# A change to a kernel

A Trainium2 kernel in raw Bass. Each change is traced through the code before it is run; then its result is given, and at the end why.

## The inputs

From the reference program:

~~~python
kernel_name = 'mk_flamingo_gated_d2_seqx_r4_65f1d5'
~~~

The reference program's inputs, by name, type and shape:

~~~text
x: float32 [16, 256, 256]
ctx_2048: float32 [16, 256, 512]
mask_BxS2_if0: int32 [16, 256]
g_xattn: float32 [2]
g_ffn: float32 [2]
L0_xattn_Wq: float32 [256, 1024]
L0_xattn_Wkv: float32 [512, 2048]
L0_xattn_null_kv: float32 [2, 64]
L0_xattn_Wout: float32 [1024, 256]
L0_xattn_ln_scale: float32 [256]
L0_xattn_ln_bias: float32 [256]
L0_ffn_w1: float32 [1024, 256]
L0_ffn_b1: float32 [1024]
L0_ffn_w2: float32 [256, 1024]
L0_ffn_b2: float32 [256]
L1_xattn_W_in: float32 [256, 256]
L1_xattn_b_in: float32 [256]
L1_xattn_g_res: float32 [256]
L1_xattn_g_init: float32 [512]
L1_ffn_router_scale: float32 [256]
L1_ffn_router_w: float32 [256, 8]
L1_ffn_gating_w: float32 [8, 2, 512, 256]
L1_ffn_linear_w: float32 [8, 512, 256]
L1_ffn_per_expert_scale: float32 [8]
~~~

## The kernel

This version passes the check below. Parts that the changes do not touch are left out, as marked.

~~~python
import numpy as np
import concourse.bass as bass
from concourse import mybir
from contextlib import ExitStack
FP32 = mybir.dt.float32
FP16 = mybir.dt.float16
FP8 = mybir.dt.float8e4
I32 = mybir.dt.int32
U32 = mybir.dt.uint32
ALU = mybir.AluOpType
ACT = mybir.ActivationFunctionType
AX = mybir.AxisListType
P = 128
NB, NTOK, D = 16, 256, 256
CTX = 512
HEADS, DH = 16, 64
INNER = HEADS * DH
HID0 = 4 * D
E, HID, TOPK = 8, 512, 2
TT = NTOK // P
KD, KC, KF, KH0 = D // P, CTX // P, INNER // P, HID0 // P
PAIRS = HEADS // 2
NTOKENS = NB * NTOK
WS = 64.0
SM = DH ** -0.5
LOGP = np.float32(-0.001)
DT = float(-np.log(-np.expm1(LOGP)))
BCOEF = float(np.exp(LOGP))
EXPERT_ROWS = NTOKENS
N_TILES = NTOKENS * TOPK // P + E
TABLE_COLS = ((E - 1) * EXPERT_ROWS + N_TILES * P + P - 1) // P
# ... lines 32 to 46 stand in the diff
    def __init__(self, half, par):
        self.half, self.par = half, par
# ... lines 49 to 53 left out
class WorkBanks:
# ... lines 55 to 57 left out
        self.full = [list(c) for c in self.count]
# ... lines 59 to 61 left out
    def units(self, parts, base):
        at, local, pos = {}, [[0] * NWORK, [0] * NWORK], 0
        for name, halved, part in UNITS:
# ... lines 65 to 83 left out
        self.full = self.count
# ... lines 85 to 87 left out
        self.base = self.count if isinstance(step, int) else self.full + (step - 1) * self.per
# ... lines 89 to 97 left out
def at_least(eng, sem, value):
    if not (isinstance(value, int) and value <= 0):
        eng.wait_ge(sem, value)
# ... lines 101 to 103 left out
    one = view[bass.ds(n, 1)]
    return one.rearrange("o p a b -> (o p) a b") if len(one.shape) == 4 else one.rearrange("o p a -> (o p) a")
def pick1(i):
    return slice(i, i + 1) if isinstance(i, int) else bass.ds(i, 1)
VECTOR_STEPS = 55
POOL_STEPS = 19
def build(nc, x, ctx, lens, g_xattn, g_ffn, Wq, Wkv, null_kv, Wout, ln_scale, ln_bias, w1, b1, w2, b2,
          W_in, b_in, g_res, g_init, router_scale, router_w, gating_w, linear_w, expert_scale, out):
    es = ExitStack()
    with es:
        phase = [es]
        def sb(name, shape, dt=FP32):
# ... lines 116 to 130 left out
        before = sb("before", [P, P], FP16)
# ... lines 132 to 152 left out
        Wqh, Wql = sb("Wqh", [P, KD, INNER], FP16), sb("Wql", [P, KD, INNER], FP16)
        Wkh, Wkl = sb("Wkh", [P, KC, 2 * INNER], FP16), sb("Wkl", [P, KC, 2 * INNER], FP16)
        Woh, Wol = sb("Woh", [P, KF, D], FP16), sb("Wol", [P, KF, D], FP16)
        W1h, W1l = sb("W1h", [P, KD, HID0], FP16), sb("W1l", [P, KD, HID0], FP16)
# ... lines 157 to 161 left out
        b1c = sb("b1c", [P, KH0])
# ... lines 163 to 167 left out
        bidx = sb("bidx", [P, 2, NB])
        cx = [sb(f"cx{i}", [P, TT, CTX]) for i in range(2)]
# ... lines 170 to 195 left out
        xn = sb("xn", [P, TT, D])
        xTh, xTl = sb("xTh", [P, KD, NTOK], FP16), sb("xTl", [P, KD, NTOK], FP16)
        cTh, cTl = sb("cTh", [P, KC, NTOK], FP16), sb("cTl", [P, KC, NTOK], FP16)
        qh = [sb(f"qh{i}", [P, KF, NTOK], FP16) for i in range(2)]
        ql = [sb(f"ql{i}", [P, KF, NTOK], FP16) for i in range(2)]
        kh = [sb(f"kh{i}", [P, KF, NTOK], FP16) for i in range(2)]
        kl = [sb(f"kl{i}", [P, KF, NTOK], FP16) for i in range(2)]
        vh = [sb(f"vh{i}", [P, TT, INNER], FP16) for i in range(2)]
        vl = [sb(f"vl{i}", [P, TT, INNER], FP16) for i in range(2)]
# ... lines 205 to 209 left out
        prob = sb("prob", [P, 2, TT, NTOK])
        mx = sb("mx", [P, 2, TT])
        nm = sb("nm", [P, 2, TT])
        rs = sb("rs", [P, 2, TT])
        d0 = sb("d0", [P, 2, TT])
        p0 = sb("p0", [P, 2, TT])
# ... lines 216 to 218 left out
        p0T = sb("p0T", [HEADS, NTOK])
        pTh, pTl = sb("pTh", [P, 2, 2, NTOK], FP16), sb("pTl", [P, 2, 2, NTOK], FP16)
# ... lines 221 to 223 left out
        x1Th, x1Tl = sb("x1Th", [P, KD, NTOK], FP16), sb("x1Tl", [P, KD, NTOK], FP16)
        hq = sb("hq", [P, KH0, NTOK], FP8)
        x2 = sb("x2", [P, TT, D])
        xh = sb("xh", [P, TT, D])
        xhTh, xhTl = sb("xhTh", [P, KD, NTOK], FP16), sb("xhTl", [P, KD, NTOK], FP16)
        onehot = sb("onehot", [P, 2, NTOK], FP16)
        bnd = sb("bnd", [P, NTOK])
        bcur = sb("bcur", [P, 2, 1])
        bcur2 = sb("bcur2", [P, 2])
        cum = sb("cum", [P, NTOK])
        arg = sb("arg", [P, 2, NTOK])
        dec = sb("dec", [P, 2, NTOK])
        x3 = sb("x3", [P, TT, D])
        x4 = sb("x4", [P, TT, D])
        x4T = sb("x4T", [P, KD, NTOK])
        st = {n: sb("st_" + n, [P, TT, 6]) for n in ("ln1", "lno", "ln2", "ln3", "ln4")}
        mv = {n: sb("mv_" + n, [P, TT, 2]) for n in st}
        rstd = {n: sb("rstd_" + n, [P, TT]) for n in st}
# ... lines 242 to 257 left out
        dl = sb("dl", [P, TT, 1])
        wk = sb("wk", [P, TT, TOPK])
# ... lines 260 to 263 left out
        gsp = sb("gsp", [P, 2, KD, HID], FP16)
# ... lines 265 to 280 left out
        S = [pb("S0"), pb("S1")]
        T = [pb("T0"), pb("T1")]
        O = pb("O")
        W = [pb(f"W{i}") for i in range(NWORK)]
# ... lines 285 to 301 left out
        full = [sem(f"work_full{k}") for k in range(NWORK)]
        half = [sem(f"work_high{k}") for k in range(NWORK)]
        free = [sem(f"work_free{k}") for k in range(NWORK)]
# ... lines 305 to 309 left out
        s_nrm = {n: sem("norm_" + n) for n in ("ln1", "ln2", "ln3", "ln4")}
        s_sim = [sem("scores0"), sem("scores1")]
        s_max = [sem("max0"), sem("max1")]
        s_exp = [sem("exp0"), sem("exp1")]
        s_d0 = sem("null_arg")
        s_p0 = sem("null_exp")
        s_prob = sem("prob_normed")
        s_pT = [sem("probT0"), sem("probT1")]
        s_pTh = [sem("probT_high0"), sem("probT_high1")]
        s_pTl = [sem("probT_low0"), sem("probT_low1")]
        s_pv = sem("attn_out")
        s_oh = sem("attn_high")
        s_ol = sem("attn_low")
# ... lines 323 to 330 left out
        s_argm = sem("decay_arg")
        s_dec = sem("decay_exp")
# ... lines 333 to 335 left out
        s_dl = sem("logit_gap")
        s_e1 = sem("second_exp")
        s_rec = sem("records_ready")
        s_scat = [sem(f"records_out{i}") for i in range(TT * TOPK)]
        s_x3o, s_x4o = sem("x3_out"), sem("x4_out")
        s_lsp = sem("linear_split")
        s_go, s_lo = sem("gating_out"), sem("linear_out")
        s_bcur = sem("boundaries_picked")
# ... lines 344 to 347 left out
        s_xp, s_xgh, s_xgl = sem("rows_T"), sem("rows_T_high"), sem("rows_T_low")
# ... lines 349 to 401 left out
        def wait_apart(eng, sem, value):
            if isinstance(value, int):
                at_least(eng, sem, value)
            else:
                value = eng.compute_val(value)
                eng.wait_ge(s_init, 1)
                eng.wait_ge(sem, value)
# ... lines 409 to 492 left out
            def link(ins):
                made[0] += 1
                ins.then_inc(s_made, 1)
                pool.wait_ge(s_made, made[0])
# ... lines 497 to 527 left out
                def link(ins):
                    n = own.add()
                    ins.then_inc(s_pool, 1)
                    wait_apart(pool, s_pool, n)
# ... lines 532 to 610 left out
        def _(act):
            A = nc.scalar.activation
# ... lines 613 to 617 left out
            def natural_out(dst, unit, scale=1.0, **form):
                act.wait_ge(s_upe, unit)
                A(dst, banks_of[unit][:, :], ACT.Copy, scale=scale, **form).then_inc(s_uact, 1)
# ... lines 621 to 636 left out
            act.wait_ge(s_init, 1)
            work = WorkBanks()
# ... lines 639 to 648 stand in the diff
                    A(dst, W[k][:, :], ACT.Copy, scale=scale).then_inc(half[k], 1)
# ... lines 650 to 736 stand in the diff
                act.wait_ge(s_scat[c], 16 * NB)
            def table_in(i, r):
                at = act.value_load(row0[0:1, pick1(i)], min_val=0, max_val=TABLE_ROWS - P)
                act.dma_start(trow[r][:, :], table_d[bass.ds(at, P), :]).then_inc(s_tab[r], 16)
            def x_high(i, r):
                act.wait_ge(s_xp, i + 1)
                A(xgh[r % 2][:, :, :].rearrange("p a b -> p (a b)"), XP[:, 0:D], ACT.Copy).then_inc(s_xgh, 1)
            def tile(i, quarter, r, front, back):
# ... lines 745 to 748 left out
                if back:
                    act.wait_ge(s_ap, i)
                    at_least(act, s_lin, i - 1)
                    A(aH[:, :], AP_[:, :], ACT.Copy).then_inc(s_ah, 1)
                if front:
                    act.wait_ge(s_g0, i + 1)
                    at_least(act, s_act, i)
                    A(gel[:, :], G0[:, :], ACT.Gelu_apprx_tanh, scale=1 / WS).then_inc(s_gel, 1)
# ... lines 757 to 763 left out
        def _(pe):
# ... lines 765 to 769 left out
            def tr(o, src, n=P):
                return nc.tensor.transpose(o, src, ident[0:n, 0:n])
# ... lines 772 to 782 left out
            def w2_unit(unit, m):
                for c in range(4):
                    ins = tr(banks_of[unit][:, c * P:(c + 1) * P],
                             w2s[:, c % 2, (2 * m + c // 2) * P:(2 * m + c // 2 + 1) * P])
                ins.then_inc(s_upe, 1)
# ... lines 788 to 811 left out
            def step(i, parts):
                work.begin(i.n, parts)
                nxt, post = i.shift(1), i.shift(-1)
                N_, B_ = nxt.par, i.par
                def bank(name, m=0):
                    k, nfull, _ = work.at[name][m]
                    at_least(pe, free[k], nfull - 1)
                    return W[k], full[k]
                def evicted(name, m=0):
                    k, nfull, _ = work.at[name][m]
                    pe.wait_ge(free[k], nfull)
# ... lines 823 to 835 left out
                def prob_T(j):
                    pe.wait_ge(s_prob, i.n * 8 + j + 1)
                    for h in range(2):
                        at_least(pe, s_pTl[h], i.n * 8 + j)
                        for t in range(TT):
                            for kt in range(2):
                                ins = tr(T[h][:, kt * NTOK + t * P:kt * NTOK + (t + 1) * P],
                                         prob[:, h, t, kt * P:(kt + 1) * P])
                        ins.then_inc(s_pT[h], 1)
                def values(j):
                    if j % 2 == 0:
                        at_least(pe, s_ol, i.n * 4 + j // 2)
                    for h in range(2):
                        pe.wait_ge(s_pTl[h], i.n * 8 + j + 1)
# ... lines 850 to 858 left out
                    ins.then_inc(s_pv, 1)
                def p0T_unit():
                    o, s = bank("p0T")
# ... lines 862 to 876 stand in the diff
                    for k in range(KD):
                        for t in range(TT):
                            ins = tr(o[:, k * NTOK + t * P:k * NTOK + (t + 1) * P], src[:, t, k * P:(k + 1) * P])
                    ins.then_inc(s, 1)
                def columns(name, m, wh, wl, kk, xh_, xl_, off=0):
                    o, s = bank(name, m)
                    for f in range(2):
                        c = slice(off + (2 * m + f) * P, off + (2 * m + f + 1) * P)
                        for k in range(kk):
# ... lines 886 to 891 stand in the diff
                    o, s = bank("v", m)
                    tok = slice((m // 2) * P, (m // 2 + 1) * P)
                    c = slice(INNER + (m % 2) * 512, INNER + (m % 2 + 1) * 512)
                    for k in range(KC):
                        ins = mm3(o[:, :], cTh[:, k, tok], cTl[:, k, tok], Wkh[:, k, c], Wkl[:, k, c],
                                  k == 0, k == KC - 1)
                    ins.then_inc(s, 1)
# ... lines 899 to 916 left out
                def w2_unit():
                    for k, nfull, _ in work.at["w1"]:
                        wait_apart(pe, free[k], nfull)
                    k, nfull, _ = work.at["w2"][0]
# ... lines 921 to 927 left out
                def count_unit():
                    pe.wait_ge(s_hot, post.n + 1)
                    o, s = bank("count")
                    M(o[:, 0:NTOK], ones16[:, :], onehot[:, 0, :], start=True, stop=False)
                    M(o[:, 0:NTOK], ones16[:, :], onehot[:, 1, :], start=False, stop=True).then_inc(s, 1)
                def win_unit():
# ... lines 934 to 951 left out
                def logits_unit():
                    evicted("x4T")
                    o, s = bank("logits")
                    for t in range(TT):
                        for k in range(KD):
                            ins = M(o[:, t * E:(t + 1) * E], x4T[:, k, t * P:(t + 1) * P], rw[:, k, :],
                                    start=(k == 0), stop=(k == KD - 1))
                    ins.then_inc(s, 1)
                def rank_unit():
                    pe.wait_ge(s_ms, post.n + 1)
                    o, s = bank("rank")
                    M(o[:, 0:E], before[:, :], msel[:, 0, :], start=True, stop=True)
                    M(o[:, E:2 * E], before[:, :], msel[:, 1, :], start=True, stop=False)
# ... lines 965 to 1040 stand in the diff
                pe.wait_ge(s_xg[r], 16 * (quarter + 1))
                at_least(pe, s_xgl, i)
                for k in range(KD):
# ... lines 1044 to 1085 left out
        def _(dve):
            V = nc.vector
            made = [0]
            def link(ins):
                made[0] += 1
                ins.then_inc(s_madev, 1)
                dve.wait_ge(s_madev, made[0])
# ... lines 1093 to 1115 left out
            def low(n):
                dve.wait_ge(s_high, n + 1)
                V.scalar_tensor_tensor(chunks[n][2], stg[n % 2], WS, chunks[n][1], ALU.mult, ALU.subtract)\
                    .then_inc(s_stage, 1)
# ... lines 1120 to 1148 left out
            work = WorkBanks()
            def step(i, parts):
                own.begin(i.n)
                work.begin(i.n, parts)
                nxt, post = i.shift(1), i.shift(-1)
# ... lines 1154 to 1156 left out
                def link(ins):
                    dve.wait_ge(s_step, done(ins))
                def low(name, m, dst, hi, scale=1.0):
                    k, _, nhalf = work.at[name][m]
                    dve.wait_ge(half[k], nhalf)
                    V.scalar_tensor_tensor(dst, W[k][:, :], scale, hi, ALU.mult, ALU.subtract).then_inc(free[k], 1)
                def flat(ap):
                    return ap.rearrange("p a b -> p (a b)")
# ... lines 1165 to 1171 left out
                def normed(name, b, dst, src, scale):
                    dve.wait_ge(s_rstd[name], b.n + 1)
                    for t in range(TT):
                        ins = V.tensor_scalar(dst[:, t, :], src[t], mv[name][:, t, 0:1], scale[:, t:t + 1],
                                              ALU.subtract, ALU.mult)
                    return ins
                def tiles(buf):
                    return [buf[:, t, :] for t in range(TT)]
                def attn_low(m):
# ... lines 1181 to 1187 stand in the diff
                        V.scalar_tensor_tensor(nm[:, h, :], mx[:, h, :], -SM, ns0[i.par][:, :, 2 * j + h],
                                               ALU.mult, ALU.min).then_inc(s_max[h], 1)
                    for h in range(2):
                        dve.wait_ge(s_max[h], i.n * 8 + j + 1)
# ... lines 1192 to 1197 stand in the diff
                    link(V.tensor_tensor(den[:, :, :], rs[:, :, :], p0[:, :, :], ALU.add))
                    link(V.reciprocal(rden[:, :, :], den[:, :, :]))
                    V.tensor_tensor(p0n[i.par][:, :, 2 * j:2 * j + 2].rearrange("p t h -> p h t"), p0[:, :, :],
# ... lines 1201 to 1205 left out
                def attn_out():
                    k, nfull, _ = work.at["wout"][0]
# ... lines 1208 to 1217 stand in the diff
                    link(ins)
                    dve.wait_ge(s_xb, post.n + 1)
                    link(V.tensor_tensor(x1[:, :, :], x1[:, :, :], xb[:, :, :], ALU.add))
                    stats("ln2", tiles(x1))
                def ffn_out():
                    k, nfull, _ = work.at["w2"][0]
                    dve.wait_ge(full[k], nfull)
                    for t in range(TT):
                        ins = V.tensor_tensor(o16[:, t, :], W[k][:, t * D:(t + 1) * D], bq_b[:, :], ALU.add)
                    ins.then_inc(free[k], 1)
                    dve.wait_ge(free[k], nfull)
# ... lines 1229 to 1231 left out
                def boundaries():
                    k, nfull, _ = work.at["count"][0]
                    dve.wait_ge(full[k], nfull)
                    V.tensor_scalar(bnd[:, :], W[k][:, 0:NTOK], 1.0, None, ALU.min).then_inc(free[k], 1)
                    dve.wait_ge(free[k], nfull)
                    V.tensor_tensor_scan(cum[:, :], bnd[:, :], zrow[:, :], 0.0, ALU.add, ALU.add).then_inc(s_cum, 1)
                def second_attn_out():
                    k, nfull, _ = work.at["win"][0]
                    dve.wait_ge(full[k], nfull)
                    dve.wait_ge(s_x2b, post.n + 1)
                    at_least(dve, s_x3o, 16 * post.n)
                    V.scalar_tensor_tensor(flat(x3[:, :, :]), W[k][:, :], tgs[:, 2:3], flat(xb[:, :, :]),
                                           ALU.mult, ALU.add).then_inc(free[k], 1)
                    dve.wait_ge(free[k], nfull)
                    stats("ln4", tiles(x3))
                def select():
                    k, nfull, _ = work.at["logits"][0]
                    dve.wait_ge(full[k], nfull)
                    for t in range(TT):
                        ins = V.tensor_scalar(lg[:, t, :], W[k][:, t * E:(t + 1) * E], rr["ln4"][:, t:t + 1], None, ALU.mult)
# ... lines 1252 to 1256 left out
                    V.tensor_tensor(dl[:, :, :], mx8[:, :, 1:2], mx8[:, :, 0:1], ALU.subtract).then_inc(s_dl, 1)
# ... lines 1258 to 1265 left out
                def weigh():
# ... lines 1267 to 1269 left out
                    dve.wait_ge(s_e1, post.n + 1)
# ... lines 1271 to 1273 left out
                    for c in range(TT * TOPK):
                        at_least(dve, s_scat[c], 16 * post.n)
                    V.tensor_tensor(rec[:, :, 1].bitcast(FP32), flat(wk[:, :, :]), esc[:, :], ALU.mult)
# ... lines 1277 to 1385 stand in the diff
            def link(ins):
                made_b[0] += 1
                ins.then_inc(s_tiles, 1)
                dve.wait_ge(s_tiles, made_b[0])
# ... lines 1390 to 1449 left out
    for i, (shape, dtype) in enumerate(_OUTS):
# ... lines 1451 to 1456 left out
~~~

## The check

Each version is built for the chip and then run in the instruction-level simulator with its race detector on. The run must end, and the outputs must be finite and agree with the reference within bounds. A version can fail by a data race, a semaphore race, a deadlock, NaN or inf, wrong values, a read of memory that it has not written, or a refusal by the build. The simulator fills memory that was never written with NaN and refuses most reads of bytes that still belong to an earlier tile.

## Change 1, to the kernel above

~~~diff
--- before.py
+++ after.py
@@ -32,15 +32,15 @@
 TABLE_ROWS = TABLE_COLS * P
 ALL_ROWS = NTOKENS + P
 PRE, ATTN, POST = "pre", "attn", "post"
-UNITS = [("p0T", False, POST), ("ctxT", True, PRE), ("ctxT", True, PRE), ("xT", True, PRE), ("wout", False, POST),
-         ("q", True, PRE), ("q", True, PRE), ("q", True, PRE), ("q", True, PRE), ("s0", False, PRE),
-         ("x1T", True, POST), ("k", True, PRE),
+UNITS = [("p0T", False, POST), ("ctxT", True, PRE), ("wout", False, POST), ("ctxT", True, PRE),
+         ("xT", True, PRE), ("k", True, PRE), ("q", True, PRE), ("q", True, PRE),
+         ("k", True, PRE), ("x1T", True, POST), ("q", True, PRE), ("q", True, PRE), ("s0", False, PRE),
          ("w1", False, POST), ("w1", False, POST), ("w1", False, POST), ("w1", False, POST),
          ("k", True, PRE), ("w2", False, POST), ("count", False, POST),
-         ("k", True, PRE), ("k", True, PRE), ("xhT", True, POST),
+         ("k", True, PRE), ("v", True, PRE), ("xhT", True, POST),
          ("v", True, PRE), ("win", False, POST),
-         ("x4T", False, POST), ("v", True, PRE), ("gT", True, ATTN), ("gT", True, ATTN),
-         ("logits", False, POST), ("v", True, PRE), ("v", True, PRE), ("rank", False, POST)]
+         ("v", True, PRE), ("v", True, PRE), ("x4T", False, POST), ("logits", False, POST),
+         ("gT", True, ATTN), ("gT", True, ATTN), ("rank", False, POST)]
 NWORK = 3
 LOOP_STEPS = NB - 4
 class Batch:
@@ -639,10 +639,6 @@
             def step(i, parts):
                 work.begin(i.n, parts)
                 nxt, post = i.shift(1), i.shift(-1)
-                def halved(name, dst, scale=1.0):
-                    for m, (k, nfull, _) in enumerate(work.at[name]):
-                        act.wait_ge(full[k], nfull)
-                        A(dst(m), W[k][:, :], ACT.Copy, scale=scale).then_inc(half[k], 1)
                 def one(name, m, dst, scale=1.0):
                     k, nfull, _ = work.at[name][m]
                     act.wait_ge(full[k], nfull)
@@ -650,87 +646,110 @@
                 def attn_high(m):
                     act.wait_ge(s_pv, i.n * 8 + 2 * m + 2)
                     A(aTh[:, 2 * m:2 * m + 2, :].rearrange("p a b -> p (a b)"), O[:, :], ACT.Copy).then_inc(s_oh, 1)
+                def flat(ap):
+                    return ap.rearrange("p a b -> p (a b)")
+                def prob_high(j):
+                    for h in range(2):
+                        act.wait_ge(s_pT[h], i.n * 8 + j + 1)
+                        at_least(act, s_pv, i.n * 8 + j)
+                        A(flat(pTh[:, h, :, :]), T[h][:, :], ACT.Copy).then_inc(s_pTh[h], 1)
+                def exps(j):
+                    for h in range(2):
+                        act.wait_ge(s_max[h], i.n * 8 + j + 1)
+                        at_least(act, s_pT[h], i.n * 8 + j)
+                        for t in range(TT):
+                            ins = A(prob[:, h, t, :], S[h][:, t * NTOK:(t + 1) * NTOK], ACT.Exp,
+                                    bias=nm[:, h, t:t + 1], scale=SM, accum_out=rs[:, h, t:t + 1])
+                        ins.then_inc(s_exp[h], 1)
+                    act.wait_ge(s_d0, i.n * 8 + j + 1)
+                    A(p0[:, :, :], d0[:, :, :], ACT.Exp).then_inc(s_p0, 1)
+                def whole(name, dst):
+                    k, nfull, _ = work.at[name][0]
+                    act.wait_ge(full[k], nfull)
+                    A(dst, W[k][0:dst.shape[0], 0:dst.shape[1]], ACT.Copy).then_inc(free[k], 1)
+                def q_high(m):
+                    one("q", m, flat(qh[nxt.par][:, 2 * m:2 * m + 2, :]), 1 / WS)
+                def k_high(m):
+                    one("k", m, flat(kh[nxt.par][:, 2 * m:2 * m + 2, :]), 1 / WS)
+                def v_high(m):
+                    one("v", m, vh[nxt.par][:, m // 2, (m % 2) * 512:(m % 2 + 1) * 512], 1 / WS)
+                pre, post_, attn = PRE in parts, POST in parts, ATTN in parts
                 for j in range(PAIRS):
-                    if ATTN in parts:
-                        for h in range(2):
-                            act.wait_ge(s_max[h], i.n * 8 + j + 1)
-                            at_least(act, s_pT[h], i.n * 8 + j)
-                            for t in range(TT):
-                                ins = A(prob[:, h, t, :], S[h][:, t * NTOK:(t + 1) * NTOK], ACT.Exp,
-                                        bias=nm[:, h, t:t + 1], scale=SM, accum_out=rs[:, h, t:t + 1])
-                            ins.then_inc(s_exp[h], 1)
-                        act.wait_ge(s_d0, i.n * 8 + j + 1)
-                        A(p0[:, :, :], d0[:, :, :], ACT.Exp).then_inc(s_p0, 1)
-                        if j in (2, 4, 6):
-                            if j == 2 and POST in parts:
-                                k, nfull, _ = work.at["wout"][0]
-                                act.wait_ge(full[k], nfull)
-                            attn_high(j // 2 - 1)
+                    if attn and j:
+                        prob_high(j - 1)
+                    if j == 1 and pre:
+                        one("xT", 0, flat(xTh[:, :, :]))
+                    if attn:
+                        exps(j)
                     if j == 0:
-                        if POST in parts:
-                            k, nfull, _ = work.at["p0T"][0]
-                            act.wait_ge(full[k], nfull)
-                            A(p0T[:, :], W[k][0:HEADS, 0:NTOK], ACT.Copy).then_inc(free[k], 1)
-                        if PRE in parts:
+                        if post_:
+                            whole("p0T", p0T[:, :])
+                        if pre:
                             act.wait_ge(s_c[nxt.par], 16 * (nxt.half + 1))
-                            for m in range(2):
-                                one("ctxT", m, cTh[:, 2 * m:2 * m + 2, :].rearrange("p a b -> p (a b)"))
-                            one("xT", 0, xTh[:, :, :].rearrange("p a b -> p (a b)"))
+                            one("ctxT", 0, flat(cTh[:, 0:2, :]))
                             at_least(act, s_rstd["ctx"], nxt.n)
                             for t in range(TT):
                                 ins = A(sq[:, t, :], cx[nxt.par][:, t, :], ACT.Square, accum_out=css[:, t:t + 1])
                             ins.then_inc(s_css, 1)
-                    if j == 1:
-                        if PRE in parts:
-                            for m in range(4):
-                                one("q", m, qh[nxt.par][:, 2 * m:2 * m + 2, :].rearrange("p a b -> p (a b)"), 1 / WS)
-                        if POST in parts:
-                            one("x1T", 0, x1Th[:, :, :].rearrange("p a b -> p (a b)"))
+                            one("ctxT", 1, flat(cTh[:, 2:4, :]))
+                    if j == 1 and pre:
+                        k_high(0)
+                        q_high(0)
+                        q_high(1)
                     if j == 2:
-                        if PRE in parts:
-                            one("k", 0, kh[nxt.par][:, 0:2, :].rearrange("p a b -> p (a b)"), 1 / WS)
-                        if POST in parts:
-                            for m in range(4):
-                                k, nfull, _ = work.at["w1"][m]
-                                wait_apart(act, full[k], nfull)
-                                for f in range(2):
-                                    ins = A(hq[:, 2 * m + f, :], W[k][:, f * NTOK:(f + 1) * NTOK], ACT.Relu,
-                                            bias=b1c[:, 2 * m + f:2 * m + f + 1], scale=1 / WS,
-                                            saturate=False)
-                                ins.then_inc(free[k], 1)
-                    if j in (3, 4) and PRE in parts:
-                        for m in ((1,), (2, 3))[j - 3]:
-                            one("k", m, kh[nxt.par][:, 2 * m:2 * m + 2, :].rearrange("p a b -> p (a b)"), 1 / WS)
-                    if j == 4 and POST in parts:
-                        one("xhT", 0, xhTh[:, :, :].rearrange("p a b -> p (a b)"))
-                        act.wait_ge(s_argm, post.n + 1)
-                        A(dec[:, :, :], dec[:, :, :], ACT.Exp, scale=DT).then_inc(s_dec, 1)
-                    if j in (5, 6, 7) and PRE in parts:
-                        if j == 6 and POST in parts:
-                            k, nfull, _ = work.at["x4T"][0]
-                            act.wait_ge(full[k], nfull)
-                            A(x4T[:, :, :].rearrange("p a b -> p (a b)"), W[k][:, :], ACT.Copy).then_inc(free[k], 1)
-                        for m in ((0,), (1,), (2, 3))[j - 5]:
-                            one("v", m, vh[nxt.par][:, m // 2, (m % 2) * 512:(m % 2 + 1) * 512], 1 / WS)
-                    elif j == 6 and POST in parts:
-                        k, nfull, _ = work.at["x4T"][0]
-                        act.wait_ge(full[k], nfull)
-                        A(x4T[:, :, :].rearrange("p a b -> p (a b)"), W[k][:, :], ACT.Copy).then_inc(free[k], 1)
-                    if j == 6 and ATTN in parts:
-                        at_least(act, s_go, 16 * i.n)
-                        for m in range(2):
-                            one("gT", m, gsp[:, 0, m, :], WS)
-                    if j == 7 and POST in parts:
-                        act.wait_ge(s_dl, post.n + 1)
-                        A(wk[:, :, 1:2], dl[:, :, :], ACT.Exp).then_inc(s_e1, 1)
-                    if ATTN in parts:
-                        for h in range(2):
-                            act.wait_ge(s_pT[h], i.n * 8 + j + 1)
-                            at_least(act, s_pv, i.n * 8 + j)
-                            A(pTh[:, h, :, :].rearrange("p a b -> p (a b)"), T[h][:, :], ACT.Copy)\
-                                .then_inc(s_pTh[h], 1)
-                if ATTN in parts:
-                    attn_high(3)
+                        if pre:
+                            k_high(1)
+                        if attn:
+                            if post_:
+                                k, nfull, _ = work.at["wout"][0]
+                                act.wait_ge(full[k], nfull)
+                            attn_high(0)
+                        if post_:
+                            one("x1T", 0, flat(x1Th[:, :, :]))
+                        if pre:
+                            q_high(2)
+                            q_high(3)
+                    if j == 3 and post_:
+                        for m in range(4):
+                            k, nfull, _ = work.at["w1"][m]
+                            wait_apart(act, full[k], nfull)
+                            for f in range(2):
+                                ins = A(hq[:, 2 * m + f, :], W[k][:, f * NTOK:(f + 1) * NTOK], ACT.Relu,
+                                        bias=b1c[:, 2 * m + f:2 * m + f + 1], scale=1 / WS, saturate=False)
+                            ins.then_inc(free[k], 1)
+                    if j == 4:
+                        if pre:
+                            k_high(2)
+                        if attn:
+                            attn_high(1)
+                    if j == 5:
+                        if pre:
+                            k_high(3)
+                            v_high(0)
+                        if post_:
+                            one("xhT", 0, flat(xhTh[:, :, :]))
+                            act.wait_ge(s_argm, post.n + 1)
+                            A(dec[:, :, :], dec[:, :, :], ACT.Exp, scale=DT).then_inc(s_dec, 1)
+                    if j == 6:
+                        if pre:
+                            v_high(1)
+                        if attn:
+                            attn_high(2)
+                    if j == 7:
+                        if pre:
+                            v_high(2)
+                            v_high(3)
+                        if post_:
+                            whole("x4T", flat(x4T[:, :, :]))
+                        if attn:
+                            prob_high(j)
+                            at_least(act, s_go, 16 * i.n)
+                            for m in range(2):
+                                one("gT", m, gsp[:, 0, m, :], WS)
+                            attn_high(3)
+                        if post_:
+                            act.wait_ge(s_dl, post.n + 1)
+                            A(wk[:, :, 1:2], dl[:, :, :], ACT.Exp).then_inc(s_e1, 1)
             all_steps(act, [work], step)
             act.wait_ge(s_end, 1)
             for c in range(TT * TOPK):
@@ -862,15 +881,14 @@
                     for t in range(TT):
                         ins = tr(o[0:HEADS, t * P:(t + 1) * P], p0n[post.par][:, t, :])
                     ins.then_inc(s, 1)
-                def ctxT_units():
+                def ctxT_unit(m):
                     pe.wait_ge(s_c[N_], 16 * (nxt.half + 1))
-                    for m in range(2):
-                        o, s = bank("ctxT", m)
-                        for k in range(2):
-                            for t in range(TT):
-                                ins = tr(o[:, k * NTOK + t * P:k * NTOK + (t + 1) * P],
-                                         cx[N_][:, t, (2 * m + k) * P:(2 * m + k + 1) * P])
-                        ins.then_inc(s, 1)
+                    o, s = bank("ctxT", m)
+                    for k in range(2):
+                        for t in range(TT):
+                            ins = tr(o[:, k * NTOK + t * P:k * NTOK + (t + 1) * P],
+                                     cx[N_][:, t, (2 * m + k) * P:(2 * m + k + 1) * P])
+                    ins.then_inc(s, 1)
                 def rows_T(name, src, ready):
                     pe.wait_ge(*ready)
                     o, s = bank(name)
@@ -886,6 +904,10 @@
                             ins = mm3(o[:, f * NTOK:(f + 1) * NTOK], wh[:, k, c], wl[:, k, c],
                                       xh_[:, k, :], xl_[:, k, :], k == 0, k == kk - 1)
                     ins.then_inc(s, 1)
+                def q_unit(m):
+                    columns("q", m, Wqh, Wql, KD, xTh, xTl)
+                def w1_unit(m):
+                    columns("w1", m, W1h, W1l, KD, x1Th, x1Tl)
                 def k_unit(m):
                     columns("k", m, Wkh, Wkl, KC, cTh, cTl)
                 def v_unit(m):
@@ -965,76 +987,82 @@
                     M(o[:, E:2 * E], ones16[:, :], msel[:, 0, :], start=False, stop=True)
                     M(o[:, 2 * E:3 * E], ones16[:, :], msel[:, 0, :], start=True, stop=False)
                     M(o[:, 2 * E:3 * E], ones16[:, :], msel[:, 1, :], start=False, stop=True).then_inc(s, 1)
-                if ATTN in parts:
-                    for k in range(NWORK):
-                        at_least(pe, free[k], work.base[0][k])
+                pre, post_, attn = PRE in parts, POST in parts, ATTN in parts
                 for j in range(PAIRS):
-                    if ATTN in parts:
+                    if attn:
                         scores(j)
                         if j:
-                            values(j - 1)
-                    pre, post_ = PRE in parts, POST in parts
+                            prob_T(j - 1)
                     if j == 0:
                         if post_:
                             p0T_unit()
                         if pre:
-                            ctxT_units()
-                            rows_T("xT", xn, (s_nrm["ln1"], nxt.n + 1))
+                            ctxT_unit(0)
                         if post_:
                             wout_unit()
-                    if j == 1:
-                        if pre:
-                            evicted("xT")
-                            for m in range(4):
-                                columns("q", m, Wqh, Wql, KD, xTh, xTl)
+                        if pre:
+                            ctxT_unit(1)
+                    if j == 1 and pre:
+                        rows_T("xT", xn, (s_nrm["ln1"], nxt.n + 1))
+                        evicted("ctxT", 0)
+                        evicted("ctxT", 1)
+                        k_unit(0)
+                    if j == 2 and pre:
+                        k_unit(1)
+                    if j == 3 and post_:
+                        evicted("x1T")
+                        w1_unit(0)
+                        w1_unit(1)
+                    if j == 4 and pre:
+                        k_unit(2)
+                    if j == 5 and pre:
+                        k_unit(3)
+                    if j == 6 and pre:
+                        v_unit(1)
+                    if j == 7 and pre:
+                        v_unit(2)
+                    if attn and j:
+                        values(j - 1)
+                    if j == 1 and pre:
+                        evicted("xT")
+                        q_unit(0)
+                        q_unit(1)
+                    if j == 2:
+                        if post_:
+                            rows_T("x1T", xh, (s_nrm["ln2"], post.n + 1))
+                        if pre:
+                            q_unit(2)
+                            q_unit(3)
                             s0_unit()
-                        if post_:
-                            rows_T("x1T", xh, (s_nrm["ln2"], post.n + 1))
-                    if j == 2:
-                        if pre:
-                            for m in range(2):
-                                evicted("ctxT", m)
-                            k_unit(0)
-                        if post_:
-                            evicted("x1T")
-                            for m in range(4):
-                                columns("w1", m, W1h, W1l, KD, x1Th, x1Tl)
-                    if j == 3:
-                        if pre:
-                            k_unit(1)
-                        if post_:
-                            w2_unit()
-                            count_unit()
-                    if j == 4:
-                        if pre:
-                            k_unit(2)
-                            k_unit(3)
+                    if j == 3 and post_:
+                        w1_unit(2)
+                        w1_unit(3)
+                    if j == 4 and post_:
+                        w2_unit()
+                        count_unit()
+                    if j == 5:
+                        if pre:
+                            v_unit(0)
                         if post_:
                             rows_T("xhT", xh, (s_nrm["ln3"], post.n + 1))
-                    if j == 5:
-                        if pre:
-                            v_unit(0)
-                        if post_:
-                            win_unit()
-                    if j == 6:
+                    if j == 6 and post_:
+                        win_unit()
+                    if j == 7:
+                        if pre:
+                            v_unit(3)
                         if post_:
                             rows_T("x4T", x4, (s_nrm["ln4"], post.n + 1))
-                        if pre:
-                            v_unit(1)
-                        if ATTN in parts:
+                        if attn:
+                            prob_T(j)
+                        if post_:
+                            logits_unit()
+                        if attn:
                             gating_units()
-                    if j == 7:
-                        if post_:
-                            logits_unit()
-                        if pre:
-                            v_unit(2)
-                            v_unit(3)
+                            values(j)
                         if post_:
                             rank_unit()
-                    if ATTN in parts:
-                        prob_T(j)
-                if ATTN in parts:
-                    values(PAIRS - 1)
+                if pre:
+                    evicted("v", 3)
             all_steps(pe, [work], step)
             pe.wait_ge(s_end, 1)
             def x_T(i, quarter, r):
@@ -1181,7 +1209,7 @@
                     dve.wait_ge(s_oh, i.n * 4 + m + 1)
                     V.scalar_tensor_tensor(flat(aTl[:, 2 * m:2 * m + 2, :]), O[:, :], 1.0,
                                            flat(aTh[:, 2 * m:2 * m + 2, :]), ALU.mult, ALU.subtract).then_inc(s_ol, 1)
-                def softmax(j):
+                def maxima(j):
                     for h in range(2):
                         dve.wait_ge(s_sim[h], i.n * 8 + j + 1)
                         link(V.tensor_reduce(mx[:, h, :], S[h][:, :].rearrange("p (t k) -> p t k", t=TT), AX.X, ALU.max))
@@ -1192,6 +1220,12 @@
                     V.tensor_tensor(d0[:, :, :], nm[:, :, :],
                                     ns0[i.par][:, :, 2 * j:2 * j + 2].rearrange("p t h -> p h t"),
                                     ALU.subtract).then_inc(s_d0, 1)
+                def prob_low(j):
+                    for h in range(2):
+                        dve.wait_ge(s_pTh[h], i.n * 8 + j + 1)
+                        V.scalar_tensor_tensor(flat(pTl[:, h, :, :]), T[h][:, :], 1.0, flat(pTh[:, h, :, :]),
+                                               ALU.mult, ALU.subtract).then_inc(s_pTl[h], 1)
+                def divide(j):
                     dve.wait_ge(s_p0, i.n * 8 + j + 1)
                     for h in range(2):
                         dve.wait_ge(s_exp[h], i.n * 8 + j + 1)
@@ -1208,10 +1242,12 @@
                     dve.wait_ge(full[k], nfull)
                     src = [W[k][:, t * D:(t + 1) * D] for t in range(TT)]
                     stats("lno", src)
-                def attn_out_rest():
+                def attn_out_normed():
                     k, nfull, _ = work.at["wout"][0]
                     src = [W[k][:, t * D:(t + 1) * D] for t in range(TT)]
                     normed("lno", post, x1, src, rstd["lno"]).then_inc(free[k], 1)
+                def add_residual():
+                    k, nfull, _ = work.at["wout"][0]
                     dve.wait_ge(free[k], nfull)
                     for t in range(TT):
                         ins = V.tensor_tensor(x1[:, t, :], x1[:, t, :], sc_b[:, :], ALU.mult)
@@ -1277,109 +1313,127 @@
                     link(V.tensor_copy(rec[:, :, 0].rearrange("p (t k) -> p t k", k=TOPK),
                                        tokid[:, :].unsqueeze(2).broadcast_to([P, TT, TOPK])))
                     link(V.tensor_scalar(tokid[:, :], tokid[:, :], NTOK, None, ALU.add))
-                def place():
+                def rank():
                     k, nfull, _ = work.at["rank"][0]
                     dve.wait_ge(full[k], nfull)
                     link(V.tensor_tensor(rk[:, :, :], W[k][:, 0:2 * E].rearrange("p (t e) -> p t e", t=TT),
                                          table_at[:, :].unsqueeze(1).broadcast_to([P, TT, E]), ALU.add))
                     V.tensor_tensor(table_at[:, :], W[k][:, 2 * E:3 * E], table_at[:, :], ALU.add).then_inc(free[k], 1)
+                def place():
                     for kk in range(TOPK):
                         ins = V.tensor_tensor(pr[:, kk:TT * TOPK:TOPK, :], oh[:, kk:TT * TOPK:TOPK, :], rk[:, :, :], ALU.mult)
                     link(ins)
                     link(V.tensor_reduce(slotf[:, :], pr[:, :, :], AX.X, ALU.add))
                     V.tensor_copy(slot[:, :], slotf[:, :]).then_inc(s_rec, 1)
+                def q_low(m):
+                    low("q", m, flat(ql[nxt.par][:, 2 * m:2 * m + 2, :]), flat(qh[nxt.par][:, 2 * m:2 * m + 2, :]), 1 / WS)
+                def k_low(m):
+                    low("k", m, flat(kl[nxt.par][:, 2 * m:2 * m + 2, :]), flat(kh[nxt.par][:, 2 * m:2 * m + 2, :]), 1 / WS)
+                def v_low(m):
+                    c = slice((m % 2) * 512, (m % 2 + 1) * 512)
+                    low("v", m, vl[nxt.par][:, m // 2, c], vh[nxt.par][:, m // 2, c], 1 / WS)
+                pre, post_, attn = PRE in parts, POST in parts, ATTN in parts
                 for j in range(PAIRS):
-                    if j == 0 and PRE in parts:
+                    if j == 1 and post_:
+                        attn_out_normed()
+                    if attn:
+                        maxima(j)
+                    if j == 0 and pre:
                         dve.wait_ge(s_x[nxt.par], 16 * (nxt.half + 1))
                         stats("ln1", tiles(xl[nxt.par]))
-                    if ATTN in parts:
-                        softmax(j)
-                        if j in (2, 4, 6):
-                            if j == 2 and POST in parts:
-                                k, nfull, _ = work.at["wout"][0]
-                                dve.wait_ge(full[k], nfull)
-                            attn_low(j // 2 - 1)
+                    if j == 1 and pre:
+                        low("xT", 0, flat(xTl[:, :, :]), flat(xTh[:, :, :]))
+                    if attn and j:
+                        prob_low(j - 1)
+                    if j == 7 and post_:
+                        at_least(dve, s_x4o, 16 * post.n)
+                        normed("ln4", post, x4, tiles(x3), rstd["ln4"]).then_inc(s_nrm["ln4"], 1)
+                    if attn:
+                        divide(j)
                     if j == 0:
-                        if PRE in parts:
+                        if pre:
+                            low("ctxT", 0, flat(cTl[:, 0:2, :]), flat(cTh[:, 0:2, :]))
                             normed("ln1", nxt, xn, tiles(xl[nxt.par]), rstd["ln1"]).then_inc(s_nrm["ln1"], 1)
-                            for m in range(2):
-                                low("ctxT", m, flat(cTl[:, 2 * m:2 * m + 2, :]), flat(cTh[:, 2 * m:2 * m + 2, :]))
-                            low("xT", 0, flat(xTl[:, :, :]), flat(xTh[:, :, :]))
-                        if POST in parts:
+                        if post_:
                             attn_out()
+                        if pre:
+                            low("ctxT", 1, flat(cTl[:, 2:4, :]), flat(cTh[:, 2:4, :]))
                     if j == 1:
-                        if POST in parts:
+                        if pre:
+                            k_low(0)
+                        if post_:
+                            add_residual()
+                        if pre:
+                            q_low(0)
+                            q_low(1)
+                    if j == 2:
+                        if post_:
                             normed("ln2", post, xh, tiles(x1), rstd["ln2"]).then_inc(s_nrm["ln2"], 1)
-                            link(V.tensor_copy(bcur[:, :, :], bidx[:, :, pick1(post.n)]))
-                            V.tensor_copy(bcur2[:, :], flat(bcur[:, :, :])).then_inc(s_bcur, 1)
-                        if PRE in parts:
-                            for m in range(4):
-                                low("q", m, flat(ql[nxt.par][:, 2 * m:2 * m + 2, :]),
-                                    flat(qh[nxt.par][:, 2 * m:2 * m + 2, :]), 1 / WS)
+                        if pre:
+                            k_low(1)
+                        if attn:
+                            attn_low(0)
+                        if post_:
+                            low("x1T", 0, flat(x1Tl[:, :, :]), flat(x1Th[:, :, :]))
+                        if pre:
+                            q_low(2)
+                            q_low(3)
                             k, nfull, _ = work.at["s0"][0]
                             dve.wait_ge(full[k], nfull)
                             V.tensor_scalar(flat(ns0[nxt.par][:, :, :]), W[k][:, 0:TT * HEADS], -SM / WS, None, ALU.mult)\
                                 .then_inc(free[k], 1)
-                        if POST in parts:
-                            low("x1T", 0, flat(x1Tl[:, :, :]), flat(x1Th[:, :, :]))
-                    if j == 2 and PRE in parts:
-                        low("k", 0, flat(kl[nxt.par][:, 0:2, :]), flat(kh[nxt.par][:, 0:2, :]), 1 / WS)
-                    if j == 3:
-                        if PRE in parts:
-                            low("k", 1, flat(kl[nxt.par][:, 2:4, :]), flat(kh[nxt.par][:, 2:4, :]), 1 / WS)
-                        if POST in parts:
+                        if post_:
+                            link(V.tensor_copy(bcur[:, :, :], bidx[:, :, pick1(post.n)]))
+                            V.tensor_copy(bcur2[:, :], flat(bcur[:, :, :])).then_inc(s_bcur, 1)
+                    if j == 4:
+                        if pre:
+                            k_low(2)
+                        if attn:
+                            attn_low(1)
+                        if post_:
                             ffn_out()
                             boundaries()
-                    if j == 4:
-                        if POST in parts:
+                    if j == 5:
+                        if pre:
+                            k_low(3)
+                        if post_:
                             normed("ln3", post, xh, tiles(x2), s3).then_inc(s_nrm["ln3"], 1)
-                        if PRE in parts:
-                            for m in (2, 3):
-                                low("k", m, flat(kl[nxt.par][:, 2 * m:2 * m + 2, :]),
-                                    flat(kh[nxt.par][:, 2 * m:2 * m + 2, :]), 1 / WS)
-                        if POST in parts:
+                        if pre:
+                            v_low(0)
+                        if post_:
                             low("xhT", 0, flat(xhTl[:, :, :]), flat(xhTh[:, :, :]))
                             dve.wait_ge(s_dec, post.n + 1)
                             V.scalar_tensor_tensor(flat(dec[:, :, :]), flat(arg[:, :, :]), 0.0, flat(dec[:, :, :]),
                                                    ALU.is_le, ALU.mult).then_inc(s_gt, 1)
-                    if j == 5:
-                        if PRE in parts:
-                            low("v", 0, vl[nxt.par][:, 0, 0:512], vh[nxt.par][:, 0, 0:512], 1 / WS)
-                        if POST in parts:
-                            second_attn_out()
                     if j == 6:
-                        if POST in parts:
-                            at_least(dve, s_x4o, 16 * post.n)
-                            normed("ln4", post, x4, tiles(x3), rstd["ln4"]).then_inc(s_nrm["ln4"], 1)
-                        if PRE in parts:
+                        if pre:
+                            v_low(1)
+                        if attn:
+                            attn_low(2)
+                        if pre:
                             dve.wait_ge(s_rstd["ctx"], nxt.n + 1)
                             for t in range(TT):
                                 ins = V.scalar_tensor_tensor(u[nxt.par][:, t, :], cx[nxt.par][:, t, 0:D], rc[:, t:t + 1],
                                                              gi_b[:, :], ALU.mult, ALU.mult)
                             ins.then_inc(s_u, 1)
-                            low("v", 1, vl[nxt.par][:, 0, 512:1024], vh[nxt.par][:, 0, 512:1024], 1 / WS)
-                        if ATTN in parts:
+                        if post_:
+                            second_attn_out()
+                    if j == 7:
+                        if pre:
+                            v_low(2)
+                            v_low(3)
+                        if attn:
+                            prob_low(j)
+                        if post_:
+                            select()
+                        if attn:
                             for m in range(KD):
                                 low("gT", m, gsp[:, 1, m, :], gsp[:, 0, m, :], WS)
-                    if j == 7:
-                        if POST in parts:
-                            select()
-                        if PRE in parts:
-                            for m in (2, 3):
-                                c = slice((m % 2) * 512, (m % 2 + 1) * 512)
-                                low("v", m, vl[nxt.par][:, 1, c], vh[nxt.par][:, 1, c], 1 / WS)
-                        if POST in parts:
+                            attn_low(3)
+                        if post_:
+                            rank()
                             weigh()
                             place()
-                    if ATTN in parts:
-                        for h in range(2):
-                            dve.wait_ge(s_pTh[h], i.n * 8 + j + 1)
-                            V.scalar_tensor_tensor(flat(pTl[:, h, :, :]), T[h][:, :], 1.0, flat(pTh[:, h, :, :]),
-                                                   ALU.mult, ALU.subtract).then_inc(s_pTl[h], 1)
-                    if j == 0 and POST in parts:
-                        attn_out_rest()
-                if ATTN in parts:
-                    attn_low(3)
                 own.end(i.n, parts)
             all_steps(dve, [own, work], step)
             made_b = [0]
~~~

### Trace

**Step 1, inventory.**
- Hunk 1 reorders `UNITS`, which fixes the bank (`W[0..2]`) and the full/half/free counts of each unit.
- Hunk 2 (ACT) delays `pTh` copies by one pair, and moves the xT, ctxT, q, k, v, x1T, w1, xhT, x4T and gT evictions, `attn_high`, and the `dec` and `wk` exps.
- Hunks 3 to 5 (PE) make `ctxT_unit(m)` single, add `q_unit` and `w1_unit`, and reorder the step. The waits on `free[k]` against `work.base` go, and `evicted("v", 3)` arrives at the end.
- Hunks 6 to 9 (DVE) split softmax into `maxima` and `divide`, put the `pTl` lows into `prob_low`, split `attn_out_rest`, split `place` into `rank` and `place`, and reorder all lows, the `u` write and the picks into `bcur`.

**Step 2, PE order against `UNITS`.** The body of `units` is partly left out; three banks taken in turn are assumed only for this hand run.
- A full step on PE issues p0T, ctxT0, wout, ctxT1 | xT, k0, q0, q1 | k1, x1T, q2, q3, s0 | w1 ×4 | k2, w2, count | k3, v0, xhT | v1, win | v2, v3, x4T, logits, gT0, gT1, rank.
- The list reads the same way, 32 units before and after.
- Banks: p0T 0, ctxT0 1, wout 2, ctxT1 0, xT 1, k0 2, q0 0, q1 1, k1 2, x1T 0, q2 1, q3 2, s0 0, w1 1/2/0/1, k2 2, w2 0, count 1, k3 2, v0 0, xhT 1, v1 2, win 0, v2 1, v3 2, x4T 0, logits 1, gT 2/0, rank 1.
The order agrees with the counts.

**Step 3, does the first trip deadlock?**
- j=0: DVE runs `maxima(0)`, ln1 stats, `divide(0)`, the ctxT0 low, normed ln1, then `attn_out`, which waits for wout. PE needs the p0T copy for wout; ACT does it right after `exps(0)`, whose `s_d0` came from `maxima(0)`. ctxT1 on bank 0 needs p0T freed, which has happened.
- j=1: k0 on bank 2 needs wout freed. `attn_out_normed()` is DVE's first act, before `maxima(1)`. xT needs `s_nrm["ln1"]`, already raised. `values(0)` needs `prob_low(0)`, behind the xT low, and ACT offers `prob_high(0)` and xT before `exps(1)`.
- j=2: `values(1)` raises `s_pv`, then `attn_high(0)`, `attn_low(0)`. x1T needs normed ln2, which DVE runs before `k_low(1)`.
No cycle is found here.

**Step 4, middle and last trips.**
- j=3: w1[3] on bank 1 needs w1[0] freed, which ACT does without needing w1[3].
- j=4: w2 waits for all w1 evictions; count waits for `s_hot`, behind `s_bcur` raised at j=2.
- `values(4)` needs `s_ol` of 2, given by `attn_low(1)` at j=4.
- j=7: `v_low(2)` and `v_low(3)` precede `prob_low(7)`. `select()` needs logits, and ACT evicts x4T before `prob_high(7)`. PE then issues gT, `values(7)` and rank. `weigh()` needs `s_e1`, which ACT raises after `attn_high(3)`; that needs only `values(7)`.
The printed waits all have an earlier producer. The Pool order is left out; stats still arrive as ln1, lno, ln2, ln3, ln4.

**Step 5, is the removed wait on all banks replaced?** `scores(0)` of the next step reads qh, ql, kh, kl. `evicted("v", 3)` waits for the v3 low. That DVE instruction follows every q and k low on a strict FIFO queue, and each of those lows waited for ACT's high on `half[k]`. One increment thus covers `vl`, `kl`, `ql` and the highs. A step without PRE writes none of them.

**Step 6, the delayed probability pipeline.** `exps(j)` overwrites `prob` after `at_least(act, s_pT[h], i.n * 8 + j)`, the transpose of pair j-1. PE issues `scores(j)` before it, so ACT is fed. `prob_high(j-1)` overwrites `pTh` after `s_pv` reaches i.n*8+j-1. `prob_T(j)` waits for `s_pTl` of i.n*8+j before writing T. Reuse of T, `prob`, `pTh` and `pTl` is guarded.

**Step 7, single-buffered operands.** ACT writes cTh and xTh only after `full` from a transpose that PE issued after the previous step's readers; matmuls complete in order. x1Th, xhTh and x4T work likewise. kh and vh of `nxt.par` were last read by PE in step i-1. `rank()` writes rk through `link` before `place()` reads it, and `table_at` still follows the first read in DVE order. The new helpers use operand forms the code already had, with no new memory.

**Step 8, the write of `u[nxt.par]`.** Old order: `second_attn_out()` at j=5 waits `full[k]` of win, and `u` is written at j=6. New order at j=6: `v_low(1)`, `attn_low(2)`, the `u` write, `second_attn_out()`. Does anything still read the old contents?
- Take i=2: nxt is 3, post is 1. With two parities, `u[nxt.par]` holds batch 1, written during step 0, and batch 1's post work runs in step 2.
- `u` is [P, TT, D], rows by token. `dec` is [P, 2, NTOK], masked and signalled by `s_gt`, and belongs to post. The only post unit between `s_gt` and `x3` is win. A contraction of `dec` with `u` there would read exactly this buffer.
- The body of `win_unit` is left out, so this reader is inferred from lifetime and shape.

**Step 9, would another printed wait order them?**
- Before the write, DVE has waited for v1 (PE before win), for `s_oh` through `values(5)` (PE before win), and for `s_rstd["ctx"]`, fed by ACT's squares at j=0.
- PE issues `win_unit()` after `values(5)`.
- The first wait that includes win is `dve.wait_ge(full[k], nfull)` inside `second_attn_out`, now after the write.
So PE may still read batch 1 while DVE writes batch 3. Engines are unsynchronised without a semaphore. This first arises at the first step with both PRE and POST, and no printed line closes it.

**Step 10, remaining moves.** The `bcur` picks still precede the count unit, whose previous use DVE passed in `boundaries()`. `x4` keeps its `s_x4o` guard. `s_u` now rises earlier; ctxT transposes and squares of that cx are finished by then, and `u` itself is cx's last printed reader. `add_residual` still waits for `free[k]` before using x1.

**Step 11, forecast.** Bank order, waits and eviction counts hold together, and no deadlock is traced. The one ordering lost is between the win unit and the overwrite of the same-parity `u`. If win reads `u[post.par]`, as lifetime and shape suggest, the detector should report unordered PE read and DVE write. The hidden body of `win_unit` leaves real doubt. The forecast is a data race.

Verdict before the run: it fails with a data race (chance of passing: 36 in 100).

### Result

The version failed with a data race.

~~~text
RaceCondition: Single-core race (core 0)
WRITE(u0) without proper synchronization with prior op READ(u0) which is PE instruction #1282, but this WRITE is only synchronized with PE instructions through #1267.
Prior Instruction I-4362 :  PE Matmult out=[dt.float32@W0_set+256:[[512, 128], [1, 256]]] in=[dt.float32@u0_set:[[512, 128], [1, 256]], dt.float32@dec_set+128:[[512, 128], [1, 128]]] start_tensor_calc=False stop_tensor_calc=False tile_size=(128, 128) tile_position=(0, 0) 
Current Instruction I-9711 : DVE TensorScalarPtr wait:S[rstd_ctx]>=R[DVE_tmp_9327] out=[dt.float32@u0_set:[[512, 128], [1, 256]]] in=[dt.float32@cx0_set:[[1024, 128], [1, 256]], dt.float32@rc_set:[[2, 128], [1, 1]], dt.float32@gi_b_set:[[256, 128], [1, 256]]] op0=AluOpType.mult reverse0=False op1=AluOpType.mult reverse1=False apply_transpose=False is_tensor_scalar_addr=False is_scalar_tensor_tensor=True is_tensor_tensor_scan=False negate_second_output=False 
~~~

## Trying a fix

Steps 8 and 9 found this fault. I-9711 is the DVE write of `u0`; I-4362, PE #1282, reads `u0` with `dec` into W0. DVE had synchronised with PE only through #1267. The write must again follow `second_attn_out()`, whose `full[k]` wait covers win.

~~~diff
--- before.py
+++ after.py
@@ -1411,4 +1411,6 @@
                         if attn:
                             attn_low(2)
+                        if post_:
+                            second_attn_out()
                         if pre:
                             dve.wait_ge(s_rstd["ctx"], nxt.n + 1)
@@ -1417,6 +1419,4 @@
                                                              gi_b[:, :], ALU.mult, ALU.mult)
                             ins.then_inc(s_u, 1)
-                        if post_:
-                            second_attn_out()
                     if j == 7:
                         if pre:
~~~

`second_attn_out()` waits for `full[k]` of win, so every matmul that reads the old `u` precedes the later DVE write. Win needs `values(5)` and earlier DVE results, while this write serves the next batch, so no cycle appears. No increment is added or lost, and no memory is used. The remaining risk is another race in the reordered evictions or left-out Pool lines that the first report hid. Chance of passing: 84 in 100.

The patched version passed the check.

The run confirms that `full[k]` of win, waited for before the `u` write, closes the race, and that no deadlock or second fault was hidden behind it; the patched version was not run on a chip. That win reads `u` rests on a left-out body, backed by the message. The patch cures the fault. It gives up only the place of the `u` write ahead of `second_attn_out()`, so that write no longer overlaps win. The rest of the change stays.

## Why change 1 failed

The deciding rule, from the code and the message, is that a write needs a wait covering the other engine's last earlier read. Before the change `second_attn_out()` ran at j == 5 and `u` was written at j == 6, so DVE's program order put the wait first. A chip could be harmed too: the Trainium skill's architecture page says engines synchronise only through semaphores and that unsynced access is a real hazard.

The trace in hindsight. The forecast of a data race was right. Steps 8 and 9 decided it: the parity overlap, then the search for a wait that includes win. Both rested on the left-out body of `win_unit`; the message supports them by showing PE reading `u0_set` with `dec_set` into `W0_set`, which also agrees with bank 0 for win in step 2, itself an assumption about left-out lines.

Step 1 is false in its numbering: "Hunk 2 (ACT)", "Hunks 3 to 5 (PE)" and "Hunks 6 to 9 (DVE)". The diff has ten hunks: 2 and 3 are ACT, 4 to 6 PE, 7 to 10 DVE. The forecast does not depend on this. Step 10's "`s_u` now rises earlier" holds against `second_attn_out()` and the ln4 `normed` call, which both stood before the `u` write. It does not hold against the v1 low: the `u` write stays at j == 6 and moved from before that low to after it. The deadlock checks in steps 3 and 4 leave Pool's order unseen; the patched version's pass supports them.

To carry over. When a reordering moves the overwrite of a buffer ahead of another call on the same engine, check whether that call held the only wait that orders the write after another engine's last read of the old contents. With parity buffers, that reader may belong to a batch two steps older.
